# Two transformer layers with self- and cross-attention, the second with quantized weights

A Trainium2 kernel in raw Bass, and a series of changes to it. Each change is traced through the code, then its result is given.

`make_plan` lays out one list of steps for 16 attention units, eight per layer, and every engine walks that list and executes its own share of each step. PE computes scores into three `SB` banks, ACT writes their exponentials into a ring of `Pr` buffers, and PE's `pv` multiplies them with the values, `V` or from unit 8 on `V1`, into `UB`, which ACT copies into a slot of the ring `U`. In units 0 to 7 Pool adds the two halves of a pair, PE's `L` sums them into `LB`, the reciprocals travel through DRAM into `R`, and Pool scales `U` before `wo`. Projections, row maxima, transposes and `wo` share the general banks `GB`: `claim` waits on `g_free` before PE writes one, and `filled` waits on `g_ready` before one is read. Semaphore counts alone order the engines and the DMAs.

## The inputs

The reference program's inputs, by name, type and shape:

~~~text
x: float32 [4, 256, 128]
ctx_768: float32 [4, 256, 96]
L0_xattn_Wq1: float32 [128, 1024]
L0_xattn_Wk1: float32 [128, 1024]
L0_xattn_Wv1: float32 [128, 1024]
L0_xattn_Wo1: float32 [1024, 128]
L0_xattn_bo1: float32 [128]
L0_xattn_Wq2: float32 [128, 1024]
L0_xattn_Wk2: float32 [96, 1024]
L0_xattn_Wv2: float32 [96, 1024]
L0_xattn_Wo2: float32 [1024, 128]
L0_xattn_bo2: float32 [128]
L0_xattn_Wp: float32 [128, 1024]
L0_xattn_bp: float32 [1024]
L0_xattn_W2: float32 [512, 128]
L0_xattn_b2: float32 [128]
L0_xattn_g1: float32 [128]
L0_xattn_be1: float32 [128]
L0_xattn_g2: float32 [128]
L0_xattn_be2: float32 [128]
L0_xattn_g3: float32 [128]
L0_xattn_be3: float32 [128]
L1_xattn_ln1_g: float32 [128]
L1_xattn_ln1_b: float32 [128]
L1_xattn_ln2_g: float32 [128]
L1_xattn_ln2_b: float32 [128]
L1_xattn_ln3_g: float32 [128]
L1_xattn_ln3_b: float32 [128]
L1_xattn_q1_w: float32 [128, 128]
L1_xattn_k1_w: float32 [128, 128]
L1_xattn_v1_w: float32 [128, 128]
L1_xattn_o1_w: float32 [128, 128]
L1_xattn_o1_b: float32 [128]
L1_xattn_q2_w: float32 [128, 128]
L1_xattn_k2_w: float32 [128, 96]
L1_xattn_v2_w: float32 [128, 96]
L1_xattn_o2_w: float32 [128, 128]
L1_xattn_o2_b: float32 [128]
L1_xattn_ff1_w: float32 [1024, 128]
L1_xattn_ff1_b: float32 [1024]
L1_xattn_ff2_w: float32 [128, 512]
L1_xattn_ff2_b: float32 [128]
~~~

## The kernel

This version passes the check below. Parts that the changes do not touch are left out, as marked.

~~~python
from contextlib import ExitStack
import numpy as np
import concourse.bass as bass
from concourse import mybir
F32 = mybir.dt.float32
F32R = mybir.dt.float32r
ALU = mybir.AluOpType
ACT = mybir.ActivationFunctionType
AX = mybir.AxisListType
NB, T, D, C, H = 4, 256, 128, 96, 16
DH0, DH1 = 64, 8
NCH = 4
EPS = 1e-5
LEVELS = 255.0
ROUND = 12582912.0
NS, NG, NP, RING = 3, 3, 8, 13
UNITS = 4 * NB
PAIRS = H // 2
L1W = ["q1", "k1", "v1", "o1", "q2", "o2", "k2", "v2"]
FULL = 6
SPLIT = {"q1": 0, "k1": 1, "q2": 2, "k2": 3}
def make_plan():
    plan = []
    def merge(main, side):
        n = max(len(main), 1)
        items = [(8.0 * i / n, 0, i, s) for i, s in enumerate(main)]
        items += [(pos, 1, i, s) for i, (pos, s) in enumerate(side)]
        plan.extend(s for *_, s in sorted(items, key=lambda x: x[:3]))
    def attention_inputs(u, side):
        if u >= UNITS:
            return
        if u < 8:
            for m in range(4):
                side += [(0.45 + 2 * m, ("k", u, m)), (0.95 + 2 * m, ("q", u, m))]
            side += [(2 * (i // 4) + (2.1, 2.7, 3.2, 3.5)[i % 4], ("smax", u, i)) for i in range(12)]
            side.append((5.95, ("mT", u, 0)))
            side += [(4.3, ("v", u, 0)), (6.3, ("v", u, 1))]
        elif u == 8:
            side += [(4.4 + 0.2 * i, ("smax", u, i)) for i in range(8)]
            side.append((6.1, ("mT", u, 0)))
            side.append((2.0, ("v", u, 0)))
        else:
            first, step = {9: (2.4, 0.25), 10: (1.0, 0.38)}.get(u, (0.2, 0.43))
            side += [(first + step * i, ("smax", u, i)) for i in range(16)]
            side.append((max(4.6, first + step * 9), ("mT", u, 0)))
            side.append((7.9, ("mT", u, 1)))
            side.append((1.0, ("v", u, 0)))
    def rest_of_inputs(u, side):
        if u <= 8:
            if u < 8:
                side += [((0.1, 0.5, 0.8, 1.2)[i % 4], ("smax", u, i)) for i in range(12, 16)]
            else:
                side += [(1.0 + 0.15 * (i - 8), ("smax", u, i)) for i in range(8, 16)]
            side.append((1.7 if u < 8 else 2.3, ("mT", u, 1)))
        if u < 8:
            side += [(0.4, ("v", u, 2)), (2.5, ("v", u, 3))]
    plan += [("ln", 0, 0), ("wsplit", 0, 1), ("xh", 0, 0), ("wsplit", 0, 0), ("hT", 0, 0), ("kpad", 0, 0)]
    plan += [("k", 0, 0), ("q", 0, 0), ("k", 0, 1), ("q", 0, 1), ("wsplit", 0, 2), ("ln", 0, 1), ("k", 0, 2), ("q", 0, 2)]
    plan += [("smax", 0, i) for i in range(4)] + [("xh", 0, 1), ("v", 0, 0)]
    plan += [("smax", 0, i) for i in range(4, 8)] + [("mT", 0, 0), ("hT", 0, 1), ("k", 0, 3), ("q", 0, 3), ("v", 0, 1)]
    plan += [("smax", 0, 8), ("smax", 0, 9), ("st", 0, 0), ("smax", 0, 10), ("st", 0, 1), ("smax", 0, 11)]
    for u in range(UNITS + 1):
        main, side = [], []
        if u < UNITS:
            for p in range(PAIRS):
                for jc in range(2):
                    if p + 1 < PAIRS:
                        main.append(("st", u, 2 * p + 2 + jc))
                    elif u + 1 < UNITS:
                        main.append(("st", u + 1, jc))
                if p == 0 and 1 <= u <= 8:
                    main.append(("L", u - 1, PAIRS - 1))
                elif p % 2 == 0 and 1 <= p and u < 8:
                    main.append(("L", u, p - 1))
                if u < 8:
                    main.append(("pv", u, p))
                elif p % 2:
                    main.append(("pv", u, p))
        if u < 2:
            side += [(2.7, ("ln", 0, u + 2)), (3.6, ("xh", 0, u + 2)), (4.7, ("hT", 0, u + 2))]
        rest_of_inputs(u, side)
        if u == 0:
            side += [(0.9, ("csplit", 0, 0)), (2.0, ("load", 1, 0))]
        if u == 1:
            side += [(1.2 + 2.0 * k, ("wsplit", 1, k)) for k in range(3)]
        if u == 2:
            side.append((2.0, ("load", 2, 0)))
        if u == 3:
            side += [(2.7, ("wsplit", 2, 0)), (2.8, ("load", 3, 0)), (6.3, ("qstat", 0, 0))]
        if u == 4:
            side += [(0.1, ("qscal", 0, 0)), (5.4, ("load", 5, 0))]
        if u in (4, 5):
            side += [((0.4, 2.4, 5.7, 7.0)[k], ("qw", 0, 4 * (u - 4) + k)) for k in range(4)]
        if u == 5:
            side.append((7.8, ("qsplit", 0, 0)))
        if u == 7:
            side.append((2.7, ("load", 4, 0)))
        if u == 9:
            side += [(1.0, ("qstat", 1, 0)), (3.0, ("qscal", 1, 0))]
        if u in (10, 11, 12):
            side += [((0.2, 1.4, 5.7, 7.0)[k], ("qw", 1, 4 * (u - 10) + k)) for k in range(4)]
        if u == 13:
            side.append((2.0, ("qsplit", 1, 0)))
        if 6 <= u <= 13:
            side.append((5.4 if u < 8 else 4.2 if u < 10 else 1.3, ("qk", u + 2, 0)))
        if u == 7:
            side += [(3.2, ("stack", 8, 0)), (6.6, ("stack", 8, 1)), (6.7, ("stack", 9, 2))]
        if 8 <= u <= 13:
            side.append((5.0 if u < 10 else 4.1, ("stack", u + 2, 0)))
        if 9 <= u <= 14:
            side.append((0.05, ("stack", u + 1, 1)))
        attention_inputs(u + 1, side)
        c = u - 1
        if 0 <= c < 8:
            side += [(1.25, ("rcp", c, 0)), (1.8, ("rread", c, 0)), (4.9, ("wo", c, 0))]
            side += [((2.95, 3.1, 3.9, 4.1)[j], ("norm", c, j)) for j in range(4)]
            k = 1 + c // 4
            side += [(5.5, ("ln", k, c % 4)), (6.3, ("xh", k, c % 4)), (7.1, ("hT", k, c % 4))]
        elif 8 <= c < UNITS:
            side += [(0.8, ("uT", c, 0)), (1.2, ("uT", c, 1)), (1.8, ("oT", c, 0)), (2.4, ("wo", c, 0))]
            k = 2 + c // 4
            at = 3.5 if u == 9 else 2.7
            side += [(at, ("ln", k, c % 4)), (at + 0.8, ("xh", k, c % 4)), (at + 2.0, ("hT", k, c % 4))]
        for layer, first, start in ((0, 6, 0.4), (1, 13, 5.4)):
            b = u - first
            if 0 <= b < NB:
                f = 4 * layer + b
                side += [(start + 0.01 * c4, ("ff1", f, c4)) for c4 in range(NCH)] + [(start + 1.4, ("ff2", f, 0))]
                if layer == 0:
                    at, gap = (2.1, 0.9) if u < 8 else (1.9, 0.7)
                    side += [(at, ("ln", 3, b)), (at + gap, ("xh", 3, b)), (at + 2 * gap, ("hT", 3, b))]
                else:
                    side.append((7.7, ("out", b, 0)))
        merge(main, side)
    return plan
GENERAL = {"q", "k", "smax", "mT", "v", "wo", "hT", "ff1", "ff2", "qk", "uT", "oT"}
def build(nc, x_in, ctx_in, w3_in, wo_in, wp_in, w2_in, l1_in, ff1_in, ff2_in, cols_in, rows_in, out):
    plan = make_plan()
    order, uses, n_of = {}, {}, {}
    in_bank, turn, banks = [0] * (NG + 1), 0, NG
    for s in plan:
        order[s] = n_of.get(s[0], 0)
        n_of[s[0]] = order[s] + 1
        if s[0] in GENERAL:
# ... lines 145 to 147 left out
            in_bank[k] += 1
        elif s == ("rcp", 2 * NB - 1, 0):
            banks, turn = NG + 1, NG
    ctx = ExitStack()
    with ctx:
        def sb(name, shape, dt=F32, scope=ctx):
            return scope.enter_context(nc.sbuf_tensor(name, shape, dt))
        def sem(name):
            return ctx.enter_context(nc.semaphore(name))
# ... lines 157 to 163 left out
        QS, KS = [Q1, Q2], [K1, K2]
        V = sb("v", [D, 2, H * DH0])
        Pr = [sb(f"p{i}", [D, 2 * T]) for i in range(NP)]
        U = sb("u", [D, RING, T])
        R = sb("r", [D, PAIRS, T])
        Rc = sb("r_rows", [D, T])
        Wo = sb("wo", [D, PAIRS, D])
        stage = sb("stage", [D, 3, 1024])
        V1 = [w.rearrange("p (j h r) -> p j h r", j=2, h=H) for w in (stage[:, 2, :], V[:, 0, :])]
# ... lines 173 to 198 left out
        early = ExitStack()
        W3.append([sb("wqkv1_hi", [D, 3, 1024], F32R, early), sb("wqkv1_lo", [D, 3, 1024], F32R, early)])
        early.close()
        F1 = stage[:, 0, :]
        Wf.append([sb("ff1_hi", [D, 1024], F32R), sb("ff1_lo", [D, 1024], F32R)])
        W2[1] = sb("w2_1", [D, NCH, D])
        cf = sb("ctx_full", [C, NB * T])
        on = sb("o_norm", [D, 2, D])
        oT = sb("o_t", [D, T])
        r_dram = [nc.dram_tensor(f"r_scratch{i}", [H, T], F32).ap() for i in range(2)]
        qk_dram = [nc.dram_tensor(f"qk_scratch{i}", [2, 2, DH1, H, T], F32).ap() for i in range(2)]
        pad_dram = nc.dram_tensor("pad_scratch", [2, 1, H, T], F32).ap()
        ps = [ctx.enter_context(nc.psum_tensor(f"bank{i}", [D, 512], F32)) for i in range(8)]
        SB, UB, LB, GB = ps[0:NS], ps[NS], ps[NS + 1], ps[NS + 2:8] + [ps[NS + 1]]
        g_ready = [sem(f"g_ready{i}") for i in range(NG + 1)]
        g_free = [sem(f"g_free{i}") for i in range(NG + 1)]
        hi_done = sem("hi_done")
        st_done = sem("st_done")
# ... lines 217 to 221 left out
        r_put, r_got = sem("r_put"), sem("r_got")
        norm_done = sem("norm_done")
        ln_stats, ln_rstd = sem("ln_stats"), sem("ln_rstd")
        ln_applied, xb_done = sem("ln_applied"), sem("xb_done")
# ... lines 226 to 248 left out
        out_done = sem("out_done")
        hT_steps = [s for s in plan if s[0] == "hT"]
        ff1_steps = [s for s in plan if s[0] == "ff1"]
        def filled(eng, s):
            k, n = uses[s]
            eng.wait_ge(g_ready[k], n + 1)
        def emptied(eng, s):
            k, n = uses[s]
            eng.wait_ge(g_free[k], n + 1)
        def st_four(eng, u, m):
            eng.wait_ge(st_done, 16 * u + 4 * (m + 1))
        def st_half(eng, u, half):
            eng.wait_ge(st_done, 16 * u + 8 * (half + 1))
        def st_through(eng, u):
            eng.wait_ge(st_done, 16 * (u + 1))
        hi_count = {s: 0 for s in plan}
        run = 0
        for s in plan:
            if s[0] in ("q", "k", "hT", "ff1", "qk"):
                run += 2 if s[0] in ("q", "k") else 1
            hi_count[s] = run
        def u_index(u, p):
            return 8 * u + p if u < 8 else 64 + 4 * (u - 8) + p // 2
        def u_end(u):
            return 8 * (u + 1) if u < 8 else 64 + 4 * (u - 7)
        def unit_of(idx):
            return idx // 8 if idx < 64 else 8 + (idx - 64) // 4
        def released(eng, n):
            if n < 128:
                eng.wait_ge(p_used, n // 4 + 1)
            else:
                eng.wait_ge(u_ready, 64 + (n - 128) // 4 + 1)
        def wait_stacked(eng, u, half):
            k = half if ("stack", u, 0) in order else 1
            done = sum(1 for s in plan if s[0] == "stack" and s[1] <= u and (s[1] - u) % 2 == 0 and (s[2] > 0) == k)
            eng.wait_ge(stacked[u % 2][k], 64 * done)
        def kdim(a):
            return D if a % 2 == 0 else C
        def heads(m, odd):
            return slice(4 * m + odd, 4 * m + odd + 3, 2)
        ROWS = [slice(0, 64), slice(64, 128)]
        def view3(ap, n):
            return ap.rearrange("p (a b) -> p a b", a=n)
        def split_weight(eng, s):
            _, a, i = s
            eng.wait_ge(w_hi, order[s] + 1)
            if a < 2:
                r = D if i == 0 else kdim(a)
                hi, lo = (W3[a][k][0:r, i, :] for k in range(2))
                src = stage[0:r, i, :]
            else:
                hi, lo, src = Wf[0][0][:, :], Wf[0][1][:, :], stage[:, 0, :]
            eng.tensor_tensor(lo, src, hi.bitcast(F32), ALU.subtract).then_inc(w_lo[a > 0], 1)
        def split_done(eng, s):
            eng.wait_ge(w_lo[s[1] > 0], order[s] + 1 - 3 * (s[1] > 0))
        block = ctx.enter_context(nc.Block())
        @block.sync
        def _(sp):
            def load_attn(a):
                for k in (1, 0, 2):
                    r = D if k == 0 else kdim(a)
                    sp.dma_start(stage[0:r, k, :], w3_in[a][k]).then_inc(w3_loaded[k], 16)
# ... lines 311 to 317 left out
            for s in plan:
                name, u, i = s
                if name == "load":
# ... lines 321 to 332 left out
                    elif u == 5:
                        filled(sp, ("wo", 3, 0))
                        sp.dma_start(Wo[:, :, :], wo_in[1]).then_inc(wo_loaded, 16)
                    elif u == 4:
                        filled(sp, ("k", 7, 3))
                        filled(sp, ("v", 7, 3))
                        sp.wait_ge(w_lo[1], 4)
                        sp.dma_start(F1, ff1_in).then_inc(loaded[4], 16)
                        sp.dma_start(W2[1][:, :, :], ff2_in).then_inc(loaded[4], 16)
                        sp.dma_start(cf[:, :], ctx_in).then_inc(loaded[4], 16)
                elif name == "kpad":
                    sp.wait_ge(k_padded, 1)
                    for one in range(2):
                        for half in range(2):
                            sp.dma_start(pad_dram[one, :, 8 * half:8 * half + 8, :],
                                         K2[65 - one:66 - one, 0:H:2, :].bitcast(F32)).then_inc(pad_put, 16)
                elif name == "rcp":
                    sp.wait_ge(r_done, u + 1)
                    if u >= 2:
                        sp.wait_ge(r_got, 32 * (u - 1))
                    by_head = r_dram[u % 2].rearrange("(k c) i -> c k i", c=4)
                    for c in range(4):
                        sp.dma_start(by_head[c], Rc[32 * c:32 * c + 4, :]).then_inc(r_put, 16)
                elif name == "rread":
                    sp.wait_ge(r_put, 64 * (u + 1))
                    if u >= 1:
                        sp.wait_ge(norm_done, 8 * u)
                    else:
                        sp.wait_ge(c_split, 2)
                    by_side = r_dram[u % 2].rearrange("(p a) i -> a p i", a=2)
                    for a in range(2):
                        sp.dma_start(R[64 * a:64 * a + 64, :, :],
                                     by_side[a].partition_broadcast(64)).then_inc(r_got, 16)
                elif name in ("q", "k") and u < 8:
                    if u >= 1:
                        st_four(sp, u - 1, i)
                    for odd in range(2):
                        sp.wait_ge(hi_done, hi_count[s] - 1 + odd)
                        hs, own, other = heads(i, odd), ROWS[odd], ROWS[1 - odd]
                        if name == "q":
                            sp.dma_start(Q2[own, hs, :].bitcast(F32), Q1[own, hs, :].bitcast(F32)).then_inc(q_copied[i], 16)
                        else:
                            sp.dma_start(K1[other, hs, :].bitcast(F32), K1[own, hs, :].bitcast(F32)).then_inc(k_copied[i], 16)
                elif name == "mT":
                    emptied(sp, s)
                    sp.wait_ge(q_padded, 1)
                    if u >= 1:
                        st_half(sp, u - 1 if u < 8 else max(u - 2, 7), i)
# ... lines 381 to 385 left out
                elif name == "qk":
                    emptied(sp, s)
                    if order[s] >= 2:
                        for half in range(2):
                            wait_stacked(sp, u - 2, half)
                    for w in range(2):
                        for s_, part in enumerate((QKh, QKl)):
# ... lines 393 to 419 left out
        def _(g):
            chain, zeroes, quantized = [0], [0], [0]
            def link(ins):
                ins.then_inc(pool, 1)
                chain[0] += 1
                g.wait_ge(pool, chain[0])
# ... lines 426 to 435 left out
            def quantize(w, j):
                r, n = w.shape
                sc = lambda k: qs[0:r, k, j:j + 1]
                t = stage[0:r, 1, 0:n]
                link(g.tensor_scalar(t, w, sc(8), ROUND, ALU.mult, ALU.add))
                link(g.tensor_scalar(t, t, -ROUND, sc(3), ALU.add, ALU.max))
                link(g.tensor_scalar(t, t, sc(4), sc(2), ALU.min, ALU.mult))
                link(g.tensor_tensor(t, t, w, ALU.subtract))
                g.tensor_tensor(w, w, t, ALU.add).then_inc(q_quant, 1)
                g.wait_ge(q_quant, quantized[0] + 1)
                quantized[0] += 1
            for s in plan:
                name, u, i = s
                if name == "pv" and u < 8:
                    g.wait_ge(u_ready, u_index(u, i) + 1)
                    first, second = (Pr[order[("st", u, 2 * i + jc)] % NP][:, :] for jc in range(2))
                    g.tensor_tensor(first, first, second, ALU.add).then_inc(p_added, 1)
                    g.wait_ge(p_added, order[s] + 1)
                elif name == "wsplit" and u > 0:
                    split_weight(g, s)
                    split_done(g, s)
                elif name == "norm":
                    g.wait_ge(r_got, 32 * (u + 1))
                    g.wait_ge(u_free, u_end(u))
                    for p in (2 * i, 2 * i + 1):
                        at = (8 * u + p) % RING
                        g.tensor_tensor(U[:, at, :], U[:, at, :], R[:, p, :], ALU.mult).then_inc(norm_done, 1)
                        g.wait_ge(norm_done, 8 * u + p + 1)
                elif name == "ln":
                    n = order[s]
                    g.wait_ge(ln_stats, n + 1)
                    link(g.tensor_scalar(rs0[:, :], mv[:, :, 1], EPS, None, ALU.add))
                    g.tensor_tensor(rs[:, :], rs0[:, :], mhalf[:, :], ALU.pow).then_inc(ln_rstd, 1)
                    g.wait_ge(ln_rstd, n + 1)
                elif name == "xh":
                    g.wait_ge(ln_applied, order[s] + 1)
                    if order[s] == 0:
                        g.wait_ge(misc_in, 32)
                    for t in range(2):
                        ins = g.tensor_tensor(x[:, 2 * i + t, :], x[:, 2 * i + t, :], rows[:, u, :], ALU.add)
                        if t == 0:
                            link(ins)
                    ins.then_inc(xb_done, 1)
                    g.wait_ge(xb_done, order[s] + 1)
                elif name == "kpad":
                    for odd in range(2):
                        rest, hs = ROWS[1 - odd], slice(odd, H, 2)
                        link(g.memset(K2[rest, hs, :].bitcast(F32), 0.0))
                        g.memset(K2[rest.start:rest.start + 1, hs, :].bitcast(F32), 1.0).then_inc(k_padded, 1)
# ... lines 485 to 489 left out
                elif name == "qw":
# ... lines 491 to 495 left out
                    else:
                        quantize(W2[1][:, i - 8, :], 1)
                elif name == "v" and u in (8, 9):
                    if u == 8:
                        g.wait_ge(w_lo[1], 3)
# ... lines 501 to 508 left out
        def _(act):
            for s in plan:
# ... lines 511 to 527 left out
                elif name in ("q", "k"):
# ... lines 529 to 531 left out
                    for odd in range(2):
                        act.activation((Q1 if name == "q" else K1)[ROWS[odd], heads(i, odd), :],
                                       view3(bank[ROWS[odd], :], 2), ACT.Copy).then_inc(hi_done, 1)
                elif name == "mT":
                    filled(act, s)
                    if u >= 1:
# ... lines 538 to 554 left out
                elif name == "st":
                    n = order[s]
                    act.wait_ge(st_done, n + 1)
                    if n >= NP:
                        released(act, n - NP)
                    act.activation(Pr[n % NP][:, :], SB[n % NS][:, :], ACT.Exp,
                                   scale=float(DH0 if u < 8 else DH1) ** -0.5).then_inc(exp_done, 1)
                elif name == "pv":
                    n = u_index(u, i)
                    act.wait_ge(u_ready, n + 1)
                    if n >= RING:
                        w = unit_of(n - RING)
                        filled(act, ("wo", w, 0) if w < 8 else ("uT", w, 1))
                    act.activation(U[:, n % RING, :], UB[:, 0:T], ACT.Copy).then_inc(u_free, 1)
                elif name == "hT":
                    filled(act, s)
                    if order[s] == 0:
# ... lines 572 to 589 left out
                elif name == "oT":
                    filled(act, s)
                    if u > 8:
                        filled(act, ("wo", u - 1, 0))
                    act.activation(oT[:, :], bank[:, 0:T], ACT.Copy).then_inc(free, 1)
        @block.vector
        def _(v):
            chain = [0]
            def link(ins):
                ins.then_inc(dve, 1)
                chain[0] += 1
                v.wait_ge(dve, chain[0])
# ... lines 602 to 604 left out
            for s in plan:
# ... lines 606 to 609 left out
                if name == "csplit":
# ... lines 611 to 614 left out
                    v.tensor_tensor(clo[:, :], raw, chi[:, :].bitcast(F32), ALU.subtract).then_inc(c_split, 1)
                elif name == "wsplit" and u == 0:
                    split_weight(v, s)
                elif name in ("q", "k"):
# ... lines 619 to 647 left out
                elif name == "wo":
                    filled(v, s)
                    b = u % 4
                    v.wait_ge(xb_done, order[("xh", [0, 1, 3, 4][u // 4], b)] + 1)
                    v.tensor_tensor(x[:, 2 * b:2 * b + 2, :], view3(bank[:, 0:T], 2), x[:, 2 * b:2 * b + 2, :],
                                    ALU.add).then_inc(free, 1)
                elif name == "ff2":
                    filled(v, s)
                    b = u % 4
                    v.wait_ge(xb_done, order[("xh", 2 + 3 * (u // 4), b)] + 1)
                    v.tensor_tensor(x[:, 2 * b:2 * b + 2, :], view3(bank[:, 0:T], 2), x[:, 2 * b:2 * b + 2, :],
                                    ALU.add).then_inc(free, 1)
# ... lines 660 to 685 left out
                elif name == "hT":
# ... lines 687 to 691 left out
                    v.tensor_scalar(dst, bank[:, 0:T], cols[:, 2 * u:2 * u + 1], cols[:, 2 * u + 1:2 * u + 2],
                                    ALU.mult, ALU.add).then_inc(free, 1)
                    emptied(v, s)
                    v.tensor_tensor(hl[:, i, :], dst, hh[:, i, :].bitcast(F32), ALU.subtract).then_inc(h_split, 1)
                elif name == "ff1":
# ... lines 697 to 701 left out
                    v.scalar_tensor_tensor(gT[:, i, :], bank[:, T:2 * T], cols[:, 12 + 8 * layer + i:13 + 8 * layer + i],
                                           gl[:, i % 2, :], ALU.add, ALU.mult).then_inc(free, 1)
                elif name == "qk":
                    v.wait_ge(hi_done, hi_count[s])
# ... lines 706 to 710 left out
                elif name == "uT":
# ... lines 712 to 717 left out
                    v.tensor_tensor(on[:, i, :].rearrange("p (h d) -> p h d", d=DH1), w[:, :, 0:DH1],
                                    rec.unsqueeze(2).to_broadcast([D, H, DH1]), ALU.mult).then_inc(free, 1)
                elif name == "qstat":
                    v.wait_ge(loaded[3 + u], 32 if u == 0 else 48)
# ... lines 722 to 755 left out
        def _(pe):
            def claim(s):
                k, n = uses[s]
                if n:
                    pe.wait_ge(g_free[k], n)
                elif k == NG:
                    pe.wait_ge(r_done, 8)
                return GB[k]
            def three(dst, w, m, k, start=True, stop=True):
                pe.matmul(dst, w[0], m[0], start=start, stop=False, skip_group_check=True)
                pe.matmul(dst, w[1], m[0], start=False, stop=False, skip_group_check=True)
                return pe.matmul(dst, w[0], m[1], start=False, stop=stop, skip_group_check=True)
            pe.wait_ge(consts, 1)
            for s in plan:
# ... lines 770 to 773 left out
                if name in ("q", "k"):
                    a, b = u // 4, u % 4
                    j = 0 if name == "q" else 1
                    of_ctx = a == 1 and name == "k"
                    split_done(pe, ("wsplit", a, j))
                    if of_ctx:
                        pe.wait_ge(c_split, 2)
                        src = [chi[:, b * T:b * T + T], clo[:, b * T:b * T + T]]
                    else:
                        pe.wait_ge(h_split, order[("hT", a, b)] + 1)
                        src = [hh[:, b, :], hl[:, b, :]]
                    rk = C if of_ctx else D
                    for k in range(2):
                        at = D * (2 * i + k)
                        ins = three(bank[:, k * T:k * T + T], [W3[a][z][0:rk, j, at:at + D] for z in range(2)], src, rk)
                    ins.then_inc(ready, 1)
                elif name == "smax":
                    p, ic = i // 2, i % 2
                    if u < 8:
# ... lines 793 to 805 left out
                    ins.then_inc(ready, 1)
                elif name == "mT":
                    emptied(pe, ("smax", u, 8 * i + 7))
                    for ic in range(2):
                        ins = pe.transpose(bank[0:8, ic * D:ic * D + D], negm[u % 2][:, ic, i, :], ident[:, :])
                    ins.then_inc(ready, 1)
                elif name == "v":
                    b = u % 4
                    if u < 8:
                        a, dk, half, jc = u // 4, kdim(u // 4), i // 2, i % 2
                        split_done(pe, ("wsplit", a, 2))
                        at = b * T + jc * D
                        if a == 0:
                            pe.wait_ge(h_split, order[("hT", 0, b)] + 1)
                            keys = [w[:, b, jc * D:jc * D + D] for w in (hh, hl)]
                        else:
                            pe.wait_ge(c_split, 2)
                            keys = [chi[:, at:at + D], clo[:, at:at + D]]
                        w = [W3[a][k][0:dk, 2, 512 * half:512 * half + 512] for k in range(2)]
                        ins = three(bank[:, :], keys, w, dk)
                    else:
                        pe.wait_ge(q_quant, 8)
                        j = L1W.index("v1" if u < 12 else "v2")
                        if u < 12:
                            pe.wait_ge(h_split, order[("hT", 3, b)] + 1)
                        else:
                            pe.wait_ge(loaded[4], 48)
                        for jc in range(2):
                            at = b * T + jc * D
                            keys = hf1[:, b, jc * D:jc * D + D] if u < 12 else cf[:, at:at + D]
                            ins = pe.matmul(bank[:, jc * D:jc * D + D], keys, L1[0:D if u < 12 else C, j, :],
                                            start=True, stop=True)
                    ins.then_inc(ready, 1)
                elif name == "st":
                    n, p, jc = order[s], i // 2, i % 2
                    if n >= NS:
                        pe.wait_ge(exp_done, n - NS + 1)
                    pe.wait_ge(m_row[p // 4], 32 * (u + 1))
                    bank = SB[n % NS]
                    if u < 8:
                        pe.wait_ge(k_padded, 2)
# ... lines 847 to 860 left out
                elif name == "pv":
# ... lines 862 to 866 left out
                    if u < 8:
                        emptied(pe, ("v", u, 2 * (i // 4)))
                        emptied(pe, ("v", u, 2 * (i // 4) + 1))
                        for jc in range(2):
                            pr = Pr[order[("st", u, 2 * i + jc)] % NP]
                            for j in range(2):
                                h = 2 * i + j
                                ins = pe.matmul(bank[64 * j:64 * j + 64, 0:T], V[:, jc, DH0 * h:DH0 * h + DH0],
                                                pr[:, j * T:j * T + T], start=(jc == 0), stop=(jc == 1))
                    else:
                        emptied(pe, ("v", u, 0))
                        pe.wait_ge(zeroed, 1 if u == 8 else 2)
                        for jc in range(2):
                            for c in range(4):
                                h = 4 * (i // 2) + c
                                pr = Pr[order[("st", u, 2 * (h // 2) + jc)] % NP]
                                ins = pe.matmul(bank[32 * c:32 * c + 32, 0:T], V1[u % 2][:, jc, h, :],
                                                pr[:, (h % 2) * T:(h % 2) * T + T], start=(jc == 0), stop=(jc == 1),
                                                tile_position=(0, 32 * c))
                    ins.then_inc(u_ready, 1)
                elif name == "L":
                    k = i // 2
                    if k == 0 and u >= 1:
                        pe.wait_ge(r_done, u)
                    pe.wait_ge(p_added, 8 * u + i + 1)
                    for c in range(4):
                        h = 4 * k + c
                        pr = Pr[order[("st", u, 2 * (h // 2))] % NP]
                        ins = pe.matmul(LB[32 * c:32 * c + 32, 0:T], lsel[:, k, :], pr[:, (h % 2) * T:(h % 2) * T + T],
                                        start=(k == 0), stop=(k == 3), tile_position=(0, 32 * c))
                    ins.then_inc(p_used, 1)
                elif name == "wo":
                    if u < 8:
                        pe.wait_ge(wo_loaded, 16 * (u // 4 + 1))
                        pe.wait_ge(norm_done, 8 * (u + 1))
                        for t in range(2):
                            for p in range(PAIRS):
                                ins = pe.matmul(bank[:, t * D:t * D + D], U[:, (8 * u + p) % RING, t * D:t * D + D],
                                                Wo[:, p, :], start=(p == 0), stop=(p == PAIRS - 1))
                    else:
                        emptied(pe, ("oT", u, 0))
                        j = L1W.index("o1" if u < 12 else "o2")
                        for t in range(2):
                            ins = pe.matmul(bank[:, t * D:t * D + D], oT[:, t * D:t * D + D], L1[:, j, :],
                                            start=True, stop=True)
                    ins.then_inc(ready, 1)
                elif name == "hT":
                    pe.wait_ge(ln_applied, order[s] + 1)
                    for t in range(2):
                        ins = pe.transpose(bank[:, t * D:t * D + D], xhat[:, t, :], ident[:, :])
                    ins.then_inc(ready, 1)
                elif name == "ff1":
                    layer, b = u // 4, u % 4
                    pe.wait_ge(h_split, order[("hT", 2 + 3 * layer, b)] + 1)
                    if layer == 0:
                        split_done(pe, ("wsplit", 2, 0))
                    else:
                        pe.wait_ge(q_split, 2)
                    for half, ch in ((0, NCH + i), (1, i)):
                        ins = three(bank[:, half * T:half * T + T], [w[:, ch * D:ch * D + D] for w in Wf[layer]],
                                    [hh[:, b, :], hl[:, b, :]], D)
                    ins.then_inc(ready, 1)
# ... lines 929 to 940 left out
                elif name == "qk":
                    b, cross = u % 4, u >= 12
                    pe.wait_ge(q_split, 1)
                    pe.wait_ge(h_split, order[("hT", 4 if cross else 3, b)] + 1)
                    for half, nm in ((0, "q2" if cross else "q1"), (1, "k2" if cross else "k1")):
                        r = C if nm == "k2" else D
                        k = SPLIT[nm]
                        src = [chi[:, b * T:b * T + T], clo[:, b * T:b * T + T]] if nm == "k2" else [hh[:, b, :], hl[:, b, :]]
                        ins = three(bank[:, half * T:half * T + T], [L1hi[0:r, k, :], L1lo[0:r, k, :]], src, r)
                    ins.then_inc(ready, 1)
                elif name == "uT":
                    pe.wait_ge(u_free, u_end(u))
                    for g4 in range(4):
                        at = (64 + 4 * (u - 8) + g4) % RING
                        ins = pe.transpose(bank[:, g4 * D:g4 * D + D], U[:, at, i * D:i * D + D], ident[:, :])
                    ins.then_inc(ready, 1)
                elif name == "oT":
# ... lines 958 to 962 left out
def kernel(**inputs):
# ... lines 964 to 969 left out
    arrays = {
        "x_tok": by_p(a["x"], 2 * NB),
        "ctx_t": flat(a["ctx_768"].reshape(NB * T, C).T),
        **{f"{w.lower()}{k}": a[f"{L0}{w}{k}"] for w in ("Wq", "Wk", "Wv") for k in (1, 2)},
        "wo1": by_p(a[L0 + "Wo1"], PAIRS), "wo2": by_p(a[L0 + "Wo2"], PAIRS),
        "wp": a[L0 + "Wp"], "w2": by_p(a[L0 + "W2"], NCH),
        "l1_full": flat(np.stack([a[f"{L1n}{n}_w"].T for n in L1W[:FULL]], 1)),
# ... lines 977 to 986 left out
    t = {n: nc.dram_tensor("in_" + n, w.shape, F32, kind="ExternalInput").ap() for n, w in arrays.items()}
    out = nc.dram_tensor("out", (D, 2 * NB, D), F32, kind="ExternalOutput").ap()
# ... lines 989 to 995 left out
~~~

## The check

Each version is built for the chip and then run in the instruction-level simulator with its race detector on. The run must end, and the outputs must be finite and agree with the reference within bounds. A version can fail by a data race (a PSUM bank conflict among them), a semaphore race, a deadlock, NaN or inf, wrong values, a read of memory that it has not written, or a refusal by the build. The simulator fills memory that was never written with NaN and refuses most reads of bytes that still belong to an earlier tile.

## Change 1, to the kernel above

~~~diff
--- before.py
+++ after.py
@@ -13,7 +13,7 @@
 EPS = 1e-5
 LEVELS = 255.0
 ROUND = 12582912.0
-NS, NG, NP, RING = 3, 3, 8, 13
+NS, NG, NP, RING = 3, 3, 8, 12
 UNITS = 4 * NB
 PAIRS = H // 2
 L1W = ["q1", "k1", "v1", "o1", "q2", "o2", "k2", "v2"]
@@ -48,10 +48,10 @@
     def rest_of_inputs(u, side):
         if u <= 8:
             if u < 8:
-                side += [((0.1, 0.5, 0.8, 1.2)[i % 4], ("smax", u, i)) for i in range(12, 16)]
+                side += [((0.1, 0.7, 1.2, 1.5)[i % 4], ("smax", u, i)) for i in range(12, 16)]
             else:
                 side += [(1.0 + 0.15 * (i - 8), ("smax", u, i)) for i in range(8, 16)]
-            side.append((1.7 if u < 8 else 2.3, ("mT", u, 1)))
+            side.append((1.8 if u < 8 else 2.3, ("mT", u, 1)))
         if u < 8:
             side += [(0.4, ("v", u, 2)), (2.5, ("v", u, 3))]
     plan += [("ln", 0, 0), ("wsplit", 0, 1), ("xh", 0, 0), ("wsplit", 0, 0), ("hT", 0, 0), ("kpad", 0, 0)]
@@ -356,7 +356,7 @@
                 elif name == "rread":
                     sp.wait_ge(r_put, 64 * (u + 1))
                     if u >= 1:
-                        sp.wait_ge(norm_done, 8 * u)
+                        sp.wait_ge(norm_done, 4 * u)
                     else:
                         sp.wait_ge(c_split, 2)
                     by_side = r_dram[u % 2].rearrange("(p a) i -> a p i", a=2)
@@ -457,10 +457,10 @@
                 elif name == "norm":
                     g.wait_ge(r_got, 32 * (u + 1))
                     g.wait_ge(u_free, u_end(u))
-                    for p in (2 * i, 2 * i + 1):
-                        at = (8 * u + p) % RING
-                        g.tensor_tensor(U[:, at, :], U[:, at, :], R[:, p, :], ALU.mult).then_inc(norm_done, 1)
-                        g.wait_ge(norm_done, 8 * u + p + 1)
+                    at = (8 * u + 2 * i) % RING
+                    g.tensor_tensor(U[:, at:at + 2, :], U[:, at:at + 2, :], R[:, 2 * i:2 * i + 2, :], ALU.mult)\
+                     .then_inc(norm_done, 1)
+                    g.wait_ge(norm_done, 4 * u + i + 1)
                 elif name == "ln":
                     n = order[s]
                     g.wait_ge(ln_stats, n + 1)
@@ -898,7 +898,7 @@
                 elif name == "wo":
                     if u < 8:
                         pe.wait_ge(wo_loaded, 16 * (u // 4 + 1))
-                        pe.wait_ge(norm_done, 8 * (u + 1))
+                        pe.wait_ge(norm_done, 4 * (u + 1))
                         for t in range(2):
                             for p in range(PAIRS):
                                 ins = pe.matmul(bank[:, t * D:t * D + D], U[:, (8 * u + p) % RING, t * D:t * D + D],
~~~

The change cuts `RING` to 12, multiplies two slots of `U` by two slices of `R` per `norm` step with one `norm_done` increment, and moves some `smax` and `mT` steps. Two things are to be checked: whether each `at:at+2` slice stays inside `U` and every `norm_done` wait matches the new count, and whether each ACT `pv` wait on `wo` can be met in plan order.

`norm` of unit u, step i, takes `at = (8 * u + 2 * i) % RING`. With `RING` 12 and an even numerator, `at` is 0, 2, 4, 6, 8 or 10, so `at:at+2` never passes 12 and covers the slots of pairs 2i and 2i + 1. Four steps per unit raise `norm_done` by 4. Pool awaits `4 * u + i + 1` after each, `rread` awaits `4 * u`, and `wo` awaits `4 * (u + 1)`. The counts agree.

ACT's `pv` of pair p awaits the owner of index 8u + p - 12. Below p = 4 that is unit u - 2, whose `wo` stands one unit earlier. From p = 4 it is unit u - 1. Among 28 `main` items `pv` of pair 4 is item 17, position 4.86, and that `wo` stands at 4.9 with nothing between.

PE therefore goes from this `pv` straight to `wo`. The `norm` steps stand at 2.95 to 4.1, and the bank's previous user precedes the `pv`. `g_ready` rises while ACT waits, before pair 5 needs `UB`. From unit 8 the owner lies two or more units back.

Verdict: it passes the check.

Result: the version passed the check.

## Change 2, on top of change 1

~~~diff
--- before.py
+++ after.py
@@ -112,10 +112,9 @@
         attention_inputs(u + 1, side)
         c = u - 1
         if 0 <= c < 8:
-            side += [(1.25, ("rcp", c, 0)), (1.8, ("rread", c, 0)), (4.9, ("wo", c, 0))]
-            side += [((2.95, 3.1, 3.9, 4.1)[j], ("norm", c, j)) for j in range(4)]
+            side += [(0.7, ("rcp", c, 0)), (1.5, ("rread", c, 0)), (4.5, ("wo", c, 0))]
             k = 1 + c // 4
-            side += [(5.5, ("ln", k, c % 4)), (6.3, ("xh", k, c % 4)), (7.1, ("hT", k, c % 4))]
+            side += [(4.9, ("ln", k, c % 4)), (5.6, ("xh", k, c % 4)), (6.5, ("hT", k, c % 4))]
         elif 8 <= c < UNITS:
             side += [(0.8, ("uT", c, 0)), (1.2, ("uT", c, 1)), (1.8, ("oT", c, 0)), (2.4, ("wo", c, 0))]
             k = 2 + c // 4
@@ -356,7 +355,7 @@
                 elif name == "rread":
                     sp.wait_ge(r_put, 64 * (u + 1))
                     if u >= 1:
-                        sp.wait_ge(norm_done, 4 * u)
+                        sp.wait_ge(norm_done, 2 * u)
                     else:
                         sp.wait_ge(c_split, 2)
                     by_side = r_dram[u % 2].rearrange("(p a) i -> a p i", a=2)
@@ -454,13 +453,14 @@
                 elif name == "wsplit" and u > 0:
                     split_weight(g, s)
                     split_done(g, s)
-                elif name == "norm":
+                elif name == "rread":
                     g.wait_ge(r_got, 32 * (u + 1))
                     g.wait_ge(u_free, u_end(u))
-                    at = (8 * u + 2 * i) % RING
-                    g.tensor_tensor(U[:, at:at + 2, :], U[:, at:at + 2, :], R[:, 2 * i:2 * i + 2, :], ALU.mult)\
-                     .then_inc(norm_done, 1)
-                    g.wait_ge(norm_done, 4 * u + i + 1)
+                    for half in range(2):
+                        at = (8 * u + 4 * half) % RING
+                        g.tensor_tensor(U[:, at:at + 4, :], U[:, at:at + 4, :],
+                                        R[:, 4 * half:4 * half + 4, :], ALU.mult).then_inc(norm_done, 1)
+                        g.wait_ge(norm_done, 2 * u + half + 1)
                 elif name == "ln":
                     n = order[s]
                     g.wait_ge(ln_stats, n + 1)
@@ -898,7 +898,7 @@
                 elif name == "wo":
                     if u < 8:
                         pe.wait_ge(wo_loaded, 16 * (u // 4 + 1))
-                        pe.wait_ge(norm_done, 4 * (u + 1))
+                        pe.wait_ge(norm_done, 2 * (u + 1))
                         for t in range(2):
                             for p in range(PAIRS):
                                 ins = pe.matmul(bank[:, t * D:t * D + D], U[:, (8 * u + p) % RING, t * D:t * D + D],
~~~

The change moves the normalization into Pool's `rread` step as two four-slot multiplies and places `rcp`, `rread`, `wo`, `ln`, `xh` and `hT` earlier. Two things are to be checked: whether each `U` slice stays inside `RING` with `norm_done` waits matching two increments per unit, and whether PE can reach the last `L` of each unit without waiting for the `r_done` that depends on it.

Pool's `rread` computes `at = (8 * u + 4 * half) % RING`. The numerator is a multiple of 4 and `RING` is 12, so `at` is 0, 4 or 8 and `at:at+4` ends at 12 or before. Each unit now raises `norm_done` by 2. Pool awaits `2 * u + half + 1`, SP's `rread` awaits `2 * u`, and `wo` awaits `2 * (u + 1)`, so `R` is rewritten only after every earlier multiply.

In units 1 to 7 the previous unit's last `L` is item 2 of 28, position 0.57, ahead of `rcp` at 0.7. In unit 8 `main` has 21 items, so this `L` stands at 0.76, behind `rcp`. That `rcp` brings `LB` into the general rotation, and claiming it needs `pe.wait_ge(r_done, 8)`.

Unit 8's four `ff1` steps stand at 0.4 to 0.43, and the next general steps, `smax` and `v`, at 1.0. None lies between 0.7 and 0.76. The last `L` has `k` = 3, so it skips its own `r_done` wait and needs only `p_added` from unit 7. PE reaches it first, and `r_done` can then rise.

Verdict: it passes the check.

Result: the version passed the check.

## Change 3, to the kernel above

~~~diff
--- before.py
+++ after.py
@@ -356,7 +356,7 @@
                 elif name == "rread":
                     sp.wait_ge(r_put, 64 * (u + 1))
                     if u >= 1:
-                        sp.wait_ge(norm_done, 8 * u)
+                        sp.wait_ge(norm_done, 4 * u)
                     else:
                         sp.wait_ge(c_split, 2)
                     by_side = r_dram[u % 2].rearrange("(p a) i -> a p i", a=2)
~~~

The change lowers the `norm_done` count that SP awaits before the `rread` DMAs from `8 * u` to `4 * u`, leaving the increments as they were. Two things are to be checked: whether all eight multiplies reading `R` for one unit finish before the next unit's DMAs write `R`, and whether the `r_done` and `r_put` waits order `rread` after the previous unit's `wo`.

Each of the four `norm` steps issues two multiplies, so units 0 to u - 1 raise `norm_done` to 8u. A wait for `4 * u` at u = 1 is met after four of unit 0's eight multiplies, while slices of `R` are still to be read. Taken alone this line does not keep the DMAs off `R`, so the order has to come from the waits ahead of it.

PE's `wo` of unit u - 1 awaits `norm_done` of 8u and stands at 4.9 in unit u. The last `L` of unit u is item 2 of unit u + 1's `main`, later on PE. The Trainium skill's page "TensorE: Matmul & The Clock Gate" says MATMULs start and complete in program order, so that `L` finishes after all 8u multiplies.

`r_done` reaches u + 1 only once unit u's sums in `LB` are complete. SP's `rcp` awaits it and then issues four DMAs of 16 each on `r_put`, and `rread` awaits `64 * (u + 1)`. Every write into `R` therefore follows the previous unit's `wo` and all eight reads before it.

Verdict: it passes the check.

Result: the version passed the check.
